# A change to a kernel

A Trainium2 kernel in raw Bass. Each change is traced through the code before it is run; then its result is given, and at the end why.

## The inputs

The reference program's inputs, by name, type and shape:

~~~text
x: float32 [3125, 64]
src: int32 [100000]
dst: int32 [100000]
edge_attr_32: float32 [100000, 32]
L1_gnn_We: float32 [32, 64]
L1_gnn_be: float32 [64]
L1_gnn_W1: float32 [64, 64]
L1_gnn_b1: float32 [64]
L1_gnn_gamma: float32 [64]
L1_gnn_beta: float32 [64]
L1_gnn_W2: float32 [64, 64]
L1_gnn_b2: float32 [64]
L2_gnn_W: float32 [64, 64]
L2_gnn_b: float32 [64]
L2_gnn_Wr: float32 [64, 64]
L2_gnn_br: float32 [64]
L3_gnn_W: float32 [64, 256]
L3_gnn_att_src: float32 [1, 4, 64]
L3_gnn_att_dst: float32 [1, 4, 64]
L3_gnn_bias: float32 [64]
~~~

## The kernel

This version passes the check below. Parts that the changes do not touch are left out, as marked.

~~~python
from contextlib import ExitStack
import concourse.bass as bass
from concourse import mybir
ALU = mybir.AluOpType
ACT = mybir.ActivationFunctionType
AX = mybir.AxisListType.X
F32 = mybir.dt.float32
F16 = mybir.dt.float16
BF16 = mybir.dt.bfloat16
I32 = mybir.dt.int32
P = 128
LO = 2048.0
class Count:
    def __init__(self, eng, sem):
        self.eng, self.sem, self.n, self.base = eng, sem, 0, 0
    def add(self, ins):
        ins.then_inc(self.sem, 1)
        self.n += 1
        return ins
    def here(self):
        self.eng.wait_ge(self.sem, self.base + self.n)
    def loop(self, i, per):
        self.base, self.n0, self.per = i * per, self.n, per
    def end(self, times):
        assert self.n - self.n0 == self.per, (self.n - self.n0, self.per)
        self.base, self.n = 0, self.n0 + self.per * times
def gnn_kernel(nc, x, dst, edges, We, be, W1, b1, gamma, beta, W2, b2, Wl, bl, Wr, br, Wg, att_s, att_d, bias_g, out):
    N, D = x.shape
    E = dst.shape[0]
    DE = edges.shape[1] - 2
    T = -(-N // P)
    W = 13
    K = 4
    WG = 11
    G = 22
    SLOT = P * K
    NW = W * WG * G
    ROW = 160
    R = E // ROW
    NC = WG * K
    KEY = T * W
    EC = DE + 2
    H = att_s.shape[1]
    TP = T * P
    BL = [(t, min(4, T - t)) for t in range(0, T, 4)]
    NB = len(BL)
    HOPS = 10
    EPS = 1e-5
    LAST = N - (T - 1) * P
    XS = 256.0
    S1 = D + 1
    RB = 5
    RING = 3
    PART = ((0, 0, 6), (1, 2, 6), (1, 6, 13), (2, 5, 13), (3, 9, 13))
    NODES = ((0, 6), (2, 13), (5, 13), (9, 13))
    ODD = [T * (b_ - a_) // 2 * 2 + 1 for a_, b_ in NODES]
    OK = [0, 152, 428, 630, 732]
    AE = DE + 1
    GE = 125
    GC = E // GE
    BIG = 3e38
    GS = H * D + H
    WIDEST = 16.0
    STEEP = 2.0 ** 40
    MOST = 2048.0
    with ExitStack() as ctx:
        def sb(name, shape, dt):
            return ctx.enter_context(nc.sbuf_tensor(name, shape, dt))
        def ps(name, shape, dt=F32):
            return ctx.enter_context(nc.psum_tensor(name, shape, dt))
        def sem(name):
            return ctx.enter_context(nc.semaphore(name))
        starts_d = nc.dram_tensor("starts_d", (256,), I32)
        C = sb("C", [P, T, TP], F16)
        eaT = sb("eaT", [65, TP], F32)
        starts_row = sb("starts_row", [1, 256], I32)
        dego = sb("dego", [P, T], F32)
# ... lines 78 to 80 left out
        ident16 = sb("ident16", [P, P], F16)
# ... lines 82 to 97 left out
        onesP = sb("onesP", [P, 1], F32)
        chk = sb("chk", [P, 2], F32)
        chk1 = sb("chk1", [1, 8], F32)
        flag = sb("flag", [1, 2], I32)
        sd = sb("sd", [P, 4], F32)
        with ExitStack() as built:
            def bb(name, shape, dt):
                return built.enter_context(nc.sbuf_tensor(name, shape, dt))
            iota_p = bb("iota_p", [P, P, K], F16)
            iota_key = bb("iota_key", [P, KEY + 1], F16)
            iota_j = bb("iota_j", [P, W, NC], F16)
            woff = bb("woff", [P, WG, K], F32)
            with ExitStack() as search:
                def tb(name, shape, dt):
                    return search.enter_context(nc.sbuf_tensor(name, shape, dt))
# ... lines 113 to 120 left out
            ohp = bb("ohp", [P, RING, P, K], F16)
            ohk = bb("ohk", [P, RING, OK[K]], F16)
            ohj = bb("ohj", [P, W, NC], F16)
            ohj32 = bb("ohj32", [P, 2, W, NC], F32)
            ki = bb("ki", [P, 2, WG, K], I32)
            key = bb("key", [P, 2, WG, K], F32)
            pl16 = bb("pl16", [P, 2, WG, K], F16)
            dl16 = bb("dl16", [P, WG, K], F16)
            dacc = bb("dacc", [P, T, 3 * W], F32)
        xs = sb("xs", [P, T, D], F32)
        with ExitStack() as layers:
            def lb(name, shape, dt):
                return layers.enter_context(nc.sbuf_tensor(name, shape, dt))
            GH = lb("GH", [P, 2, T, 2 * D], F16)
            plo = lb("plo", [P, 2, 4, D], F32)
            S = lb("S", [P, 2, 4, D], F32)
            V = lb("V", [P, 2, 4, D], F32)
# ... lines 138 to 142 left out
        F = sb("F", [P, T, 4 * S1], F16)
        acc = sb("acc", [P, T, D], F32)
        nadS = sb("nadS", [P, 4 * P], F32)
        Mr = sb("Mr", [P, RB, 4 * P], F16)
# ... lines 147 to 161 left out
        def gb(n, dt):
            a = place[0]
            place[0] += n * (1 if dt == F16 else 2)
            place[0] += place[0] % 2
            v_ = Cs[:, a:a + n * (1 if dt == F16 else 2)]
            return v_ if dt == F16 else v_.bitcast(dt)
# ... lines 168 to 193 left out
        gh_d = nc.dram_tensor("gh_d", (TP, 2 * D), F16).ap()
        ts_d = nc.dram_tensor("ts_d", (TP, GS), F32).ap()
        td_d = nc.dram_tensor("td_d", (TP, 2 * H), F32).ap()
        bank = ps("bank", [P, 8, 512])
        pk = [bank[:, i] for i in range(RING)]
        pea = [bank[:, 4 + i] for i in range(2)]
# ... lines 200 to 203 left out
        s_iota = sem("s_iota")
# ... lines 205 to 211 left out
        s_ki = sem("s_ki")
        s_pl = sem("s_pl")
        s_next = sem("s_next")
        s_ones1 = sem("s_ones1")
        s_ohj = sem("s_ohj")
        s_ohj32 = sem("s_ohj32")
        s_dacc = sem("s_dacc")
        s_oh = sem("s_oh")
        s_ohused = sem("s_ohused")
        s_evict = sem("s_evict")
        s_chk = sem("s_chk")
        s_chks = sem("s_chks")
# ... lines 224 to 233 left out
        AGO = WG
        HALVES = ((0, 6), (6, WG))
        THREES = ((0, 3), (3, 6), (6, 9), (9, WG))
        def back(w):
            return RING if w >= RING else max(k for k in range(WG) if k % RING == w) * -1 + WG + w
        def by_act(b, t):
            return t % 5 != 3 if b < NB - 1 else t % 2 == 0
        STEPS = sum(by_act(b, t) for b in range(NB) for t in range(T))
        def gathered(kk, i=None):
            return (g_gath[2 + (kk - 8) // 4], (kk - 8) % 4) if i is None else (g_gath[kk], i)
# ... lines 244 to 254 left out
        g_pad = sem("g_pad")
# ... lines 256 to 326 left out
        s_degacc = sem("s_degacc")
# ... lines 328 to 332 left out
        def _(sp):
            sp.dma_start(fs[0:1, 0:R].bitcast(I32), dst.rearrange("(r c) -> c r", c=ROW)[0:1, :], allow_slow_non_contiguous=True).then_inc(s_first, 16)
            sp.wait_ge(s_start, 1)
            sp.dma_start(starts_d.ap().rearrange("(p b) -> p b", b=2), st_i[:]).then_inc(s_startd, 16)
            sp.wait_ge(s_startd, 16)
            sp.dma_start(starts_row[:], starts_d.ap()[None, :]).then_inc(s_startrow, 16)
            sp.wait_ge(s_startrow, 16)
            def load_half(g, par, half):
                w0, w1_ = HALVES[half]
                _, begins = nc.values_load_multi_w_load_instructions(
                    starts_row[0:1, bass.ds(g * WG + w0, w1_ - w0)], engines=[mybir.EngineType.SP], min_val=0, max_val=E,
                    skip_runtime_bounds_check_because="the starts are counts, and were held to E on the chip, and SLOT edges of zeros follow the last one")
                for w, s in enumerate(begins):
                    sp.dma_start(raw[:, par, w0 + w], edges[bass.ds(s, SLOT), :].rearrange("(k p) c -> p k c", p=P)).then_inc(s_raw[par], 16)
            for g in range(2):
                for half in range(2):
                    load_half(g, g, half)
            with sp.Fori(0, G // 2 - 1) as i:
                for par in range(2):
                    g = i * 2 + (2 + par)
                    for half in range(2):
                        sp.wait_ge(s_ohused, i * (2 * WG) + (par * WG + HALVES[half][1] + AGO))
                        load_half(g, par, half)
            sp.wait_ge(s_degacc, 1)
            sp.wait_ge(s_ohused, G * WG + AGO)
            sp.wait_ge(s_eaev, G)
# ... lines 359 to 361 left out
            for e, a_ in enumerate((att_s, att_d)):
                sp.dma_start(att[:, e], a_.to_broadcast([D, H, D])).then_inc(s_x, 16)
            sp.wait_ge(s_flag, 1)
            dense = sp.value_load(flag[0:1, 0:1], min_val=0, max_val=1)
            def chunks(scan):
                with sp.Fori(0, GC) as ch:
                    sp.wait_ge(g_done, scan * GC + (ch + 1))
                    sp.dma_start(g_raw[0:GE, :], edges[bass.ds(ch * GE, GE), :]).then_inc(g_load, 16)
# ... lines 370 to 372 left out
            def general_hop(kk, par):
                with sp.If(dense == 0):
                    sp.wait_ge(s_gh, kk * NB + NB)
                    sp.dma_start(gh_d.rearrange("(t p) c -> p t c", p=P), GH[:, par]).then_inc(g_tab, 16)
                    sp.wait_ge(g_tab, kk * 16 + 16)
                    sp.sem_inc(g_pad, 1)
                    chunks(kk + 1)
# ... lines 380 to 410 left out
        def _(pool):
            pool.memset(ones[:], 1.0).then_inc(s_ones, 1)
            pool.memset(onesP[:], 1.0).then_inc(s_ones, 1)
            pool.memset(ident[:], 0.0).then_inc(s_g, 1)
            pool.memset(eps_c[:], EPS).then_inc(s_cst, 1)
            pool.wait_ge(s_g, 1)
            pool.affine_select(out=ident[:], in_=ident[:], compare_op=ALU.not_equal, fill=1.0, base=0, pattern=[[-1, P]], channel_multiplier=1).then_inc(s_cst, 1)
            pool.wait_ge(s_cst, 2)
            pool.tensor_copy(ident16[:], ident[:]).then_inc(s_cst, 1)
            pool.iota(wlo[:], pattern=[[W, 2]], base=0, channel_multiplier=2 * W, allow_small_or_imprecise_dtypes=True).then_inc(s_iota, 1)
            pool.iota(iota_p[:], pattern=[[1, P], [0, K]], base=0, channel_multiplier=0, allow_small_or_imprecise_dtypes=True).then_inc(s_iota, 1)
            pool.iota(iota_key[:], pattern=[[1, KEY + 1]], base=0, channel_multiplier=0, allow_small_or_imprecise_dtypes=True).then_inc(s_iota, 1)
            pool.iota(iota_j[:], pattern=[[1, W], [0, NC]], base=0, channel_multiplier=0, allow_small_or_imprecise_dtypes=True).then_inc(s_iota, 1)
            pool.iota(woff[:], pattern=[[W, WG], [0, K]], base=0, channel_multiplier=0, allow_small_or_imprecise_dtypes=True).then_inc(s_iota, 1)
            pool.wait_ge(s_rowidx, 1)
            for b in range(2):
                pool.indirect_dma_start(out=rows_i[:, b, :], out_offset=None, in_=dst.rearrange("(r c) -> r c", c=ROW),
                                        in_offset=bass.IndirectOffsetOnAxis(ap=row_i[:, b:b + 1], axis=0)).then_inc(s_rows, 16)
            pool.memset(C[:, :, NW:TP], 0.0).then_inc(s_iota, 1)
            pool.memset(eaT[:, NW:TP], 0.0).then_inc(s_iota, 1)
            pool.memset(dacc[:], 0.0).then_inc(s_iota, 1)
            pool.wait_ge(s_iota, 8)
            def next_keys(i, k):
                pool.wait_ge(s_ki, i * 2 + (k + 1))
                pool.sem_inc(g_pad, 1)
                pool.tensor_scalar(woff[:], woff[:], float(W * WG), None, ALU.add).then_inc(s_next, 1)
                pool.memset(raw[:, k % 2].bitcast(F32)[:, :, :, 1:2], 1.0).then_inc(s_ones1, 1)
            def out_degrees(i, k, piece):
                w0, w1_ = THREES[piece]
                n_ = (w1_ - w0) * W
                pool.wait_ge(s_evict, i * (2 * WG) + (k * WG + w1_ + AGO))
                pool.sem_inc(g_pad, 1)
                pool.wait_ge(s_dacc, i * (2 * len(THREES)) + (k * len(THREES) + piece + 1))
                pool.tensor_tensor(dacc[:, :, 0:n_], dacc[:, :, 0:n_], C[:, :, bass.ds(i * (2 * WG * W) + (k * WG + w0) * W, n_)], ALU.add).then_inc(s_dacc, 1)
            def degrees_group(i, k, more):
                for piece in range(len(THREES)):
                    if more and piece == 2:
                        next_keys(i, k + 1)
                    out_degrees(i, k, piece)
            pool.sem_inc(s_dacc, 1)
            next_keys(0, 0)
            with pool.Fori(0, G // 2 - 1) as i:
                for k in range(2):
                    degrees_group(i, k, True)
            degrees_group(G // 2 - 1, 0, True)
            degrees_group(G // 2 - 1, 1, False)
            pool.wait_ge(s_degacc, 1)
            pool.wait_ge(s_ohused, G * WG + AGO)
            pool.wait_ge(s_eaev, G)
            pool.memset(xs[:, T - 1, :], 0.0).then_inc(s_xpad, 1)
            pool.wait_ge(s_x, 64)
            def side(kk, b):
                t0, n = BL[b]
                m = kk * NB + b
                pool.wait_ge(s_xcu, m + (1 + (b == 0)))
                pool.tensor_tensor(xc[:, b % 2, 0:n, :], xs[:, t0:t0 + n, :], nrm[:, 3, t0:t0 + n, None].to_broadcast([P, n, D]), ALU.mult).then_inc(s_xc, 1)
            pool.wait_ge(s_flag, 1)
            dense = pool.value_load(flag[0:1, 0:1], min_val=0, max_val=1)
            def general_consts(done):
                pool.iota(g_iota, pattern=[[1, TP]], base=0, channel_multiplier=0, allow_small_or_imprecise_dtypes=True).then_inc(done, 1)
                pool.iota(g_jid, pattern=[[P, T]], base=0, channel_multiplier=1, allow_small_or_imprecise_dtypes=True).then_inc(done, 1)
                pool.memset(g_zero, 0.0).then_inc(done, 1)
                pool.memset(g_one, 1.0).then_inc(done, 1)
# ... lines 474 to 476 left out
            def general_hop(kk, which):
                with pool.If(dense == 0):
                    pool.wait_ge(g_tab, kk * 16 + 16)
                    pool.sem_inc(g_pad, 1)
                    with pool.Fori(0, GC) as ch:
                        pool.wait_ge(g_load, (kk + 1) * (16 * GC) + (ch * 16 + 16))
                        pool.sem_inc(g_pad, 1)
                        pool.indirect_dma_start(out=g_rows[0:GE, :], out_offset=None, in_=gh_d,
                                                in_offset=bass.IndirectOffsetOnAxis(ap=g_raw[0:GE, 0:1], axis=0)).then_inc(which[0], 16)
# ... lines 486 to 541 left out
        def _(act):
# ... lines 543 to 550 left out
            WL = 14 * 16
            act.wait_ge(s_iota, 8)
            def positions(i, k):
                act.wait_ge(s_ki, i * 2 + (k + 1))
                act.activation(pl16[:, k % 2], ki[:, 1], ACT.Copy).then_inc(s_pl, 1)
            def node_one_hot(i, k):
                act.wait_ge(s_ohj, i * 2 + (k + 1))
                act.activation(ohj32[:, k % 2], ohj[:], ACT.Copy).then_inc(s_ohj32, 1)
            def evict(i, par, w):
                wi = i * (2 * WG) + (par * WG + w)
                act.wait_ge(s_ohused, wi + (AGO + 1))
                act.activation(C[:, :, bass.ds(wi * W, W)], pk[w % RING][:, 0:KEY].rearrange("p (j t) -> p t j", t=T), ACT.Copy).then_inc(s_evict, 1)
            def build_group(i, par, more):
                for w in range(WG):
                    if w >= 1:
                        evict(i, par, w - 1)
                    if more and w == 9:
                        positions(i, par + 1)
                    if more and w == 10:
                        node_one_hot(i, par + 1)
                evict(i, par, WG - 1)
                act.activation(eaT[0:AE, bass.ds((i * 2 + par) * (WG * W), WG * W)], pea[par][0:AE, 0:WG * W], ACT.Copy).then_inc(s_eaev, 1)
            positions(0, 0)
            node_one_hot(0, 0)
# ... lines 575 to 592 left out
            def root(m, n):
                act.wait_ge(s_var, m + 1)
                act.activation(sd[:, 0:n], mv[:, 0:n, 1], ACT.Sqrt, bias=eps_c[:]).then_inc(s_sd, 1)
# ... lines 596 to 606 left out
            def l1_take(b):
                t0, n = BL[b]
                act.wait_ge(s_m7, b + 1)
                act.activation(zT[0:D, b % 2, 0:n * P], bank[0:D, 7, 0:n * P], ACT.Copy).then_inc(s_oT, 1)
            def l1_take2(b):
                t0, n = BL[b]
                act.wait_ge(s_h, b + 1)
                act.activation(eaT[0:D, t0 * P:(t0 + n) * P], bank[0:D, b, 0:n * P], ACT.Identity, bias=vecs[:, 0:1]).then_inc(s_hT, 1)
# ... lines 615 to 631 left out
            def l2_take(b):
                n = BL[b][1]
                act.wait_ge(s_m7, NB + b + 1)
                act.activation(zT[:, b % 2, 0:n * P], bank[:, 7, 0:n * P], ACT.Copy).then_inc(s_oT, 1)
# ... lines 636 to 658 left out
                    def take(b):
                        t0, n = BL[b]
                        act.wait_ge(s_Mu, h * (NB * T) + ((b + 1) * T + RB))
                        act.wait_ge(s_post, h * NB + (b + 1))
                        for jj in range(n):
                            t = t0 + jj
                            act.activation(c2[:, jj], bank[:, t % RB, 4 * S1:6 * S1], ACT.Copy).then_inc(s_c2, 1)
                            act.activation(r1[:, jj], bank[:, t % RB, 0:2 * S1], ACT.Identity, scale=hd[:, 3, t:t + 1]).then_inc(s_c2, 1)
# ... lines 667 to 690 left out
        def _(v):
# ... lines 692 to 697 left out
            v.wait_ge(s_iota, 5)
# ... lines 699 to 717 left out
            def keys(i, k, step):
                par = k % 2
                edge = raw[:, par]
                c.here()
                if step == 0:
                    v.wait_ge(s_raw[par], i * (16 * WG) + 16 * WG * (k // 2 + 1))
                    c.add(v.tensor_scalar(ki[:, 0], edge[:, :, :, 0], 7, None, ALU.arith_shift_right))
                    if k:
                        v.wait_ge(s_next, i * 2 + k)
                    c.add(v.tensor_tensor(dl16[:], edge[:, :, :, 1], woff[:], ALU.subtract))
                    if k:
                        v.wait_ge(s_pl, i * 2 + k)
                    v.tensor_scalar(ki[:, 1], edge[:, :, :, 0], 127, None, ALU.bitwise_and).then_inc(s_ki, 1)
                elif step == 1:
                    c.add(v.scalar_tensor_tensor(key[:, par], dl16[:], float(T), ki[:, 0], ALU.mult, ALU.add))
                else:
                    if k:
                        v.wait_ge(s_ohj32, i * 2 + k)
                    v.tensor_tensor(ohj[:], iota_j[:], dl16[:].rearrange("p w k -> p (w k)")[:, None, :].to_broadcast([P, W, NC]), ALU.is_equal).then_inc(s_ohj, 1)
            def build_group(i, par, more):
                v.wait_ge(s_pl, i * 2 + (par + 1))
                for w in range(WG):
                    r = w % RING
                    v.wait_ge(s_ohused, i * (2 * WG) + (par * WG + w + 1 + AGO - back(w)))
                    v.tensor_tensor(ohp[:, r], iota_p[:], pl16[:, par, w, None, :].to_broadcast([P, P, K]), ALU.is_equal)
                    for k in range(K):
                        a_ = T * NODES[k][0]
                        last = v.tensor_scalar(ohk[:, r, OK[k]:OK[k] + ODD[k]], iota_key[:, a_:a_ + ODD[k]], key[:, par, w, k:k + 1], None, ALU.is_equal)
                    last.then_inc(s_oh, 1)
                    if more and 7 <= w < 10:
                        keys(i, par + 1, w - 7)
# ... lines 749 to 751 left out
            with v.Fori(0, G // 2 - 1) as i:
                c.loop(i, 2 * 3)
# ... lines 754 to 758 left out
            v.wait_ge(s_dacc, G * len(THREES) + 1)
            v.tensor_reduce(dego[:], dacc[:], AX, ALU.add).then_inc(s_degacc, 1)
            v.sem_inc(s_free, NB)
            WL = 14 * 16
# ... lines 763 to 781 left out
            c.here()
            v.tensor_reduce(chk[:, 1:2], small[:, 0:T], AX, ALU.add).then_inc(s_chk, 1)
            v.wait_ge(s_chks, 1)
            c.add(v.tensor_scalar(chk1[:, 0:1], bank[0:1, 7, 256:257], float(E), None, ALU.is_equal))
            c.add(v.tensor_scalar(chk1[:, 1:2], bank[0:1, 7, 257:258], 0.0, None, ALU.is_equal))
            c.here()
            c.add(v.tensor_tensor(chk1[:, 2:3], chk1[:, 0:1], chk1[:, 1:2], ALU.mult))
            c.here()
            v.tensor_copy(flag[:, 0:1], chk1[:, 2:3]).then_inc(s_flag, 1)
            v.wait_ge(s_flag, 1)
            dense = v.value_load(flag[0:1, 0:1], min_val=0, max_val=1)
            def ends(done, n_):
                for e in range(2):
                    last = v.tensor_copy(g_sd[0:GE, e:e + 1], g_raw[0:GE, e:e + 1])
                    last.then_inc(done, 1)
# ... lines 797 to 817 left out
            def general_hop(kk):
                with v.If(dense == 0):
                    with v.Fori(0, GC) as ch:
                        v.wait_ge(g_load, (kk + 1) * (16 * GC) + (ch * 16 + 16))
                        v.wait_ge(g_done, (kk + 1) * GC + (ch + 1))
                        v.tensor_copy(g_sd[0:GE, 1:2], g_raw[0:GE, 1:2]).then_inc(g_vH, 1)
                        v.wait_ge(g_vH, kk * GC + (ch + 1))
                        v.tensor_scalar(g_ohd[0:GE, :], g_iota[0:GE, :], g_sd[0:GE, 1:2], None, ALU.is_equal).then_inc(g_oh, 1)
# ... lines 826 to 838 left out
            def cols(row, t0, n):
                return nrm[:, row, t0:t0 + n, None].to_broadcast([P, n, D])
            def split(src, par, t0, n):
                c.here()
                c.add(v.tensor_scalar(GH[:, par, t0:t0 + n, 0:D], src, 1.0 / LO, None, ALU.mult))
                c.here()
                v.scalar_tensor_tensor(GH[:, par, t0:t0 + n, D:2 * D], GH[:, par, t0:t0 + n, 0:D], -LO, src, ALU.mult, ALU.add).then_inc(s_gh, 1)
# ... lines 846 to 851 left out
            def high(b, n):
                return bank[:, b, 0:n * 2 * D].rearrange("p (t c) -> p t c", c=2 * D)[:, :, 0:D]
            def sums(kk, b, frees):
                t0, n = BL[b]
                v.wait_ge(s_plo, kk * NB + (b + 1))
                c.here()
                ins = v.tensor_tensor(S[:, b % 2, 0:n, :], high(b, n), plo[:, b % 2, 0:n, :], ALU.add)
                if frees:
                    ins.then_inc(s_free, 1)
                    v.wait_ge(s_free, kk * NB + (NB + b + 1))
                else:
                    c.add(ins)
                    c.here()
                return S[:, b % 2, 0:n, :]
            def l0_block(kk, b, par):
                t0, n = BL[b]
                s_ = sums(kk, b, True)
                c.add(v.tensor_tensor(s_, s_, cols(2, t0, n), ALU.mult))
                c.here()
                v.wait_ge(s_xc, kk * NB + (b + 1))
                v.wait_ge(s_gh, kk * NB + (NB + b - 1 + (b == 0)))
                v.tensor_tensor(V[:, b % 2, 0:n, :], s_, xc[:, b % 2, 0:n, :], ALU.add).then_inc(s_xcu, 1)
                v.wait_ge(s_xcu, kk * NB + (b + 3))
                split(V[:, b % 2, 0:n, :], par, t0, n)
# ... lines 876 to 1174 left out
        def _(pe):
# ... lines 1176 to 1180 left out
            pe.wait_ge(s_iota, 8)
            pe.wait_ge(s_cst, 3)
            with pe.Fori(0, G // 2) as i:
                for par in range(2):
                    g = i * 2 + par
                    pe.wait_ge(s_ohj32, g + 1)
                    pe.wait_ge(s_ones1, g + 1)
                    for w in range(WG):
                        wi = g * WG + w
                        r = w % RING
                        pe.wait_ge(s_oh, wi + 1)
                        pe.wait_ge(s_evict, wi + (1 + AGO - back(w)))
                        if w == 0:
                            pe.matmul(pea[par][0:AE, 0:3 * (TP - NW)].rearrange("p (a j) -> p a j", a=3), ident16[:, 0:AE], C[:, 0:3, NW:TP], start=True, stop=False)
                        for q_, (k, j0, j1) in enumerate(PART):
                            o = OK[k] + T * (j0 - NODES[k][0])
                            pe.matmul(pk[r][:, T * j0:T * j1], ohp[:, r, :, k], ohk[:, r, o:o + T * (j1 - j0)], start=q_ == 0, stop=q_ == len(PART) - 1)
                        for k, (j0, j1) in enumerate(NODES):
                            last = pe.matmul(pea[par][0:AE, w * W + j0:w * W + j1], raw[:, par].bitcast(F32)[:, w, k, 1:], ohj32[:, par, j0:j1, w * K + k], start=False, stop=w == WG - 1 and k == K - 1)
                        last.then_inc(s_ohused, 1)
            WL = 14 * 16
            pe.wait_ge(s_w, WL)
            pe.wait_ge(s_eaev, G)
            pe.wait_ge(s_degacc, 1)
            pe.wait_ge(s_cst, 3)
            for t in range(T):
                pe.matmul(bank[:, 7, t:t + 1], eaT[0:AE, t * P:(t + 1) * P], row0, start=t == 0, stop=False)
            pe.matmul(bank[:, 7, P:P + D], wlr[:], ident[0:D, 0:D], start=False, stop=True).then_inc(s_t7, 1)
            pe.wait_ge(s_chk, 1)
            pe.matmul(bank[0:1, 7, 256:258], onesP[:], chk[:], start=True, stop=True).then_inc(s_chks, 1)
            pe.wait_ge(s_flag, 1)
            dense = pe.value_load(flag[0:1, 0:1], min_val=0, max_val=1)
            def zeros(banks, cols_, start, sem_=None):
                for b_ in banks:
                    last = pe.matmul(bank[:, b_, 0:cols_], g_zero[0:1, 0:P], g_zero[0:1, 0:cols_], start=start, stop=not start)
                    if sem_ is not None:
                        last.then_inc(sem_, 1)
                return last
# ... lines 1219 to 1279 left out
            def l1_sum(b):
                t0, n = BL[b]
                pe.wait_ge(s_o, b + 1)
                if b >= 1:
                    pe.wait_ge(s_oT, b)
                pe.matmul(bank[0:D, 7, 0:n * P], weS[:], eaT[0:AE, t0 * P:(t0 + n) * P], start=True, stop=False)
                for j in range(n):
                    last = pe.matmul(bank[0:D, 7, j * P:(j + 1) * P], z[:, b % 2, j, 0:D], ident[:], start=False, stop=j == n - 1)
                last.then_inc(s_m7, 1)
            def l1_up(b):
                t0, n = BL[b]
                pe.wait_ge(s_oT, b + 1)
                pe.matmul(bank[0:D, b, 0:n * P], w1[:], zT[0:D, b % 2, 0:n * P], start=True, stop=True).then_inc(s_h, 1)
            def after1(b):
                if b >= 1:
                    l1_sum(b - 1)
                if b >= 2:
                    l1_up(b - 2)
# ... lines 1298 to 1308 left out
            def l2_turn(b):
                n = BL[b][1]
                pe.wait_ge(s_o, NB + b + 1)
                pe.wait_ge(s_xc, 9 * NB + b + 1)
                pe.wait_ge(s_oT, NB + b)
                for j in range(n):
                    last = pe.matmul(bank[:, 7, j * P:(j + 1) * P], z[:, b % 2, j, :], ident[:], start=j == 0, stop=j == n - 1)
                last.then_inc(s_m7, 1)
            def l2_down(b):
                n = BL[b][1]
                pe.wait_ge(s_oT, NB + b + 1)
                for j in range(n):
                    last = pe.matmul(bank[:, b, j * D:(j + 1) * D], zT[:, b % 2, j * P:(j + 1) * P], wlrT[:], start=j == 0, stop=j == n - 1)
                last.then_inc(s_y, 1)
            def after2(b):
                if b >= 1:
                    l2_turn(b - 1)
                if b >= 2:
                    l2_down(b - 2)
# ... lines 1328 to 1348 left out
            with pe.If(dense3 == 1):
                pe.sem_inc(s_Mu, RB)
                pe.sem_inc(s_nad, 1)
                with pe.Fori(0, H) as h:
# ... lines 1353 to 1361 left out
                    def nad(b):
                        t0, n = BL[b]
                        pe.matmul(bank[:, 5 + b % 2, 0:n * P], wadb[:], eaT[0:D, t0 * P:(t0 + n) * P], start=True, stop=True).then_inc(s_nad, 1)
                    nad(0)
                    nad(1)
                    for b, (t0, n) in enumerate(BL):
                        for jj in range(n):
# ... lines 1369 to 1371 left out
                            if t_ >= RB:
                                pe.wait_ge(s_ring, h * T + (t_ - RB + 2))
                            for t in range(T):
                                pe.matmul(bank[:, t_ % RB, 4 * S1:6 * S1], C[:, t, t_ * P:(t_ + 1) * P], F[:, t, 2 * S1:4 * S1], start=t == 0, stop=t == T - 1)
                        for t in range(T):
                            mi = b * T + t
                            pe.wait_ge(s_M, h * (NB * T) + (mi + 1))
                            for jj in range(n):
                                last = pe.matmul(bank[:, (t0 + jj) % RB, 0:4 * S1], Mr[:, mi % RB, jj * P:(jj + 1) * P], F[:, t, :], start=t == 0, stop=t == T - 1)
# ... lines 1381 to 1410 left out
_INS = ["L1_gnn_We", "L1_gnn_be", "L1_gnn_W1", "L1_gnn_b1", "L1_gnn_gamma", "L1_gnn_beta", "L1_gnn_W2", "L1_gnn_b2",
        "L2_gnn_W", "L2_gnn_b", "L2_gnn_Wr", "L2_gnn_br", "L3_gnn_W", "L3_gnn_att_src", "L3_gnn_att_dst", "L3_gnn_bias"]
_OUTS = [((3125, 64), "float32")]
def kernel(**inputs):
# ... lines 1415 to 1420 left out
    packed = {k: _np.ascontiguousarray(inputs[k]) for k in ("x", "dst")}
    packed["edges"] = _np.concatenate([_np.asarray(inputs["src"])[:, None], _np.asarray(inputs["dst"])[:, None],
                                       _np.asarray(inputs["edge_attr_32"]).view(_np.int32)], axis=1)
    packed["edges"] = _np.concatenate([packed["edges"], _np.zeros((512, packed["edges"].shape[1]), packed["edges"].dtype)], axis=0)
    packed.update({k: _np.ascontiguousarray(inputs[k]) for k in _INS})
    for name, a in packed.items():
        arrays[f"in_{name}_dram"] = a
        args.append(nc.dram_tensor(f"in_{name}_dram", a.shape, _mybir.dt.from_np(a.dtype), kind="ExternalInput").ap())
    for i, (shape, dtype) in enumerate(_OUTS):
        dt = _mybir.dt.from_np(_np.dtype(dtype))
        args.append(nc.dram_tensor(f"out_{i}_dram", shape, dt, kind="ExternalOutput").ap())
# ... lines 1432 to 1436 left out
~~~

## The check

Each version is built for the chip and then run in the instruction-level simulator with its race detector on. The run must end, and the outputs must be finite and agree with the reference within bounds. A version can fail by a data race, a semaphore race, a deadlock, NaN or inf, wrong values, a read of memory that it has not written, or a refusal by the build. The simulator fills memory that was never written with NaN and refuses most reads of bytes that still belong to an earlier tile.

## Change 1, to the kernel above

~~~diff
--- before.py
+++ after.py
@@ -51,10 +51,13 @@
     S1 = D + 1
     RB = 5
     RING = 3
+    SLOTS = 2
     PART = ((0, 0, 6), (1, 2, 6), (1, 6, 13), (2, 5, 13), (3, 9, 13))
     NODES = ((0, 6), (2, 13), (5, 13), (9, 13))
-    ODD = [T * (b_ - a_) // 2 * 2 + 1 for a_, b_ in NODES]
-    OK = [0, 152, 428, 630, 732]
+    WIDE = [(T * (b_ - a_) + 1) // 2 * 2 for a_, b_ in NODES]
+    OK = [sum(WIDE[:k]) for k in range(K + 1)]
+    UNITS = ((0, 3), (3, 6), (6, 9), (9, WG))
+    U = 3
     AE = DE + 1
     GE = 125
     GC = E // GE
@@ -96,16 +99,17 @@
         small = sb("small", [P, 64], F32)
         mv = sb("mv", [P, 4, 2], F32)
         onesP = sb("onesP", [P, 1], F32)
-        chk = sb("chk", [P, 2], F32)
+        chk = sb("chk", [P, 3], F32)
         chk1 = sb("chk1", [1, 8], F32)
         flag = sb("flag", [1, 2], I32)
         sd = sb("sd", [P, 4], F32)
         with ExitStack() as built:
             def bb(name, shape, dt):
                 return built.enter_context(nc.sbuf_tensor(name, shape, dt))
-            iota_p = bb("iota_p", [P, P, K], F16)
-            iota_key = bb("iota_key", [P, KEY + 1], F16)
+            iota_p = bb("iota_p", [P, P], F16)
+            iota_key = bb("iota_key", [P, OK[K]], F16)
             iota_j = bb("iota_j", [P, W, NC], F16)
+            iota_t = bb("iota_t", [P, T, NC], F16)
             woff = bb("woff", [P, WG, K], F32)
             with ExitStack() as search:
                 def tb(name, shape, dt):
@@ -118,15 +122,17 @@
                 rows_i = tb("rows_i", [P, 2, ROW], I32)
                 st_i = tb("st_i", [P, 2], I32)
             raw = bb("raw", [P, 2, WG, K, EC], I32)
-            ohp = bb("ohp", [P, RING, P, K], F16)
-            ohk = bb("ohk", [P, RING, OK[K]], F16)
+            ohp = bb("ohp", [P, SLOTS * U, K, P], F16)
+            ohk = bb("ohk", [P, SLOTS * U, OK[K]], F16)
             ohj = bb("ohj", [P, W, NC], F16)
             ohj32 = bb("ohj32", [P, 2, W, NC], F32)
+            oht = bb("oht", [P, 2, T, NC], F16)
             ki = bb("ki", [P, 2, WG, K], I32)
-            key = bb("key", [P, 2, WG, K], F32)
-            pl16 = bb("pl16", [P, 2, WG, K], F16)
+            key2 = bb("key2", [P, 2, WG, K, 2], F16)
+            pl2 = bb("pl2", [P, 2, WG, K, 2], F16)
             dl16 = bb("dl16", [P, WG, K], F16)
-            dacc = bb("dacc", [P, T, 3 * W], F32)
+            kt1 = bb("kt1", [P, WG, K], F16)
+            tv16 = bb("tv16", [P, WG, K], F16)
         xs = sb("xs", [P, T, D], F32)
         with ExitStack() as layers:
             def lb(name, shape, dt):
@@ -196,6 +202,7 @@
         td_d = nc.dram_tensor("td_d", (TP, 2 * H), F32).ap()
         bank = ps("bank", [P, 8, 512])
         pk = [bank[:, i] for i in range(RING)]
+        pdeg = bank[:, 3]
         pea = [bank[:, 4 + i] for i in range(2)]
         pf = bank[:, 6:8].rearrange("p a b -> p (a b)")
         s_first = sem("s_first")
@@ -210,13 +217,14 @@
         s_startrow = sem("s_startrow")
         s_raw = [sem(f"s_raw{i}") for i in range(2)]
         s_ki = sem("s_ki")
+        s_kt = sem("s_kt")
         s_pl = sem("s_pl")
-        s_next = sem("s_next")
         s_ones1 = sem("s_ones1")
         s_ohj = sem("s_ohj")
         s_ohj32 = sem("s_ohj32")
-        s_dacc = sem("s_dacc")
+        s_oht = sem("s_oht")
         s_oh = sem("s_oh")
+        s_deg = sem("s_deg")
         s_ohused = sem("s_ohused")
         s_evict = sem("s_evict")
         s_chk = sem("s_chk")
@@ -233,7 +241,6 @@
         g_gath = [sem(f"g_gath{j}") for j in range(4)]
         AGO = WG
         HALVES = ((0, 6), (6, WG))
-        THREES = ((0, 3), (3, 6), (6, 9), (9, WG))
         def back(w):
             return RING if w >= RING else max(k for k in range(WG) if k % RING == w) * -1 + WG + w
         def by_act(b, t):
@@ -351,10 +358,9 @@
                 for par in range(2):
                     g = i * 2 + (2 + par)
                     for half in range(2):
-                        sp.wait_ge(s_ohused, i * (2 * WG) + (par * WG + HALVES[half][1] + AGO))
+                        sp.wait_ge(s_ohused, i * (2 * WG) + (par * WG + HALVES[half][1]))
                         load_half(g, par, half)
             sp.wait_ge(s_degacc, 1)
-            sp.wait_ge(s_ohused, G * WG + AGO)
             sp.wait_ge(s_eaev, G)
             sp.wait_ge(s_xpad, 1)
             sp.dma_start(xs[:, 0:T - 1, :], x[0:(T - 1) * P, :].rearrange("(t p) d -> p t d", p=P)).then_inc(s_x, 16)
@@ -418,9 +424,11 @@
             pool.wait_ge(s_cst, 2)
             pool.tensor_copy(ident16[:], ident[:]).then_inc(s_cst, 1)
             pool.iota(wlo[:], pattern=[[W, 2]], base=0, channel_multiplier=2 * W, allow_small_or_imprecise_dtypes=True).then_inc(s_iota, 1)
-            pool.iota(iota_p[:], pattern=[[1, P], [0, K]], base=0, channel_multiplier=0, allow_small_or_imprecise_dtypes=True).then_inc(s_iota, 1)
-            pool.iota(iota_key[:], pattern=[[1, KEY + 1]], base=0, channel_multiplier=0, allow_small_or_imprecise_dtypes=True).then_inc(s_iota, 1)
+            pool.iota(iota_p[:], pattern=[[1, P]], base=0, channel_multiplier=0, allow_small_or_imprecise_dtypes=True).then_inc(s_iota, 1)
+            for k in range(K):
+                pool.iota(iota_key[:, OK[k]:OK[k + 1]], pattern=[[1, WIDE[k]]], base=T * NODES[k][0], channel_multiplier=0, allow_small_or_imprecise_dtypes=True).then_inc(s_iota, 1)
             pool.iota(iota_j[:], pattern=[[1, W], [0, NC]], base=0, channel_multiplier=0, allow_small_or_imprecise_dtypes=True).then_inc(s_iota, 1)
+            pool.iota(iota_t[:], pattern=[[1, T], [0, NC]], base=1, channel_multiplier=0, allow_small_or_imprecise_dtypes=True).then_inc(s_iota, 1)
             pool.iota(woff[:], pattern=[[W, WG], [0, K]], base=0, channel_multiplier=0, allow_small_or_imprecise_dtypes=True).then_inc(s_iota, 1)
             pool.wait_ge(s_rowidx, 1)
             for b in range(2):
@@ -428,34 +436,8 @@
                                         in_offset=bass.IndirectOffsetOnAxis(ap=row_i[:, b:b + 1], axis=0)).then_inc(s_rows, 16)
             pool.memset(C[:, :, NW:TP], 0.0).then_inc(s_iota, 1)
             pool.memset(eaT[:, NW:TP], 0.0).then_inc(s_iota, 1)
-            pool.memset(dacc[:], 0.0).then_inc(s_iota, 1)
-            pool.wait_ge(s_iota, 8)
-            def next_keys(i, k):
-                pool.wait_ge(s_ki, i * 2 + (k + 1))
-                pool.sem_inc(g_pad, 1)
-                pool.tensor_scalar(woff[:], woff[:], float(W * WG), None, ALU.add).then_inc(s_next, 1)
-                pool.memset(raw[:, k % 2].bitcast(F32)[:, :, :, 1:2], 1.0).then_inc(s_ones1, 1)
-            def out_degrees(i, k, piece):
-                w0, w1_ = THREES[piece]
-                n_ = (w1_ - w0) * W
-                pool.wait_ge(s_evict, i * (2 * WG) + (k * WG + w1_ + AGO))
-                pool.sem_inc(g_pad, 1)
-                pool.wait_ge(s_dacc, i * (2 * len(THREES)) + (k * len(THREES) + piece + 1))
-                pool.tensor_tensor(dacc[:, :, 0:n_], dacc[:, :, 0:n_], C[:, :, bass.ds(i * (2 * WG * W) + (k * WG + w0) * W, n_)], ALU.add).then_inc(s_dacc, 1)
-            def degrees_group(i, k, more):
-                for piece in range(len(THREES)):
-                    if more and piece == 2:
-                        next_keys(i, k + 1)
-                    out_degrees(i, k, piece)
-            pool.sem_inc(s_dacc, 1)
-            next_keys(0, 0)
-            with pool.Fori(0, G // 2 - 1) as i:
-                for k in range(2):
-                    degrees_group(i, k, True)
-            degrees_group(G // 2 - 1, 0, True)
-            degrees_group(G // 2 - 1, 1, False)
+            pool.wait_ge(s_iota, 11)
             pool.wait_ge(s_degacc, 1)
-            pool.wait_ge(s_ohused, G * WG + AGO)
             pool.wait_ge(s_eaev, G)
             pool.memset(xs[:, T - 1, :], 0.0).then_inc(s_xpad, 1)
             pool.wait_ge(s_x, 64)
@@ -549,10 +531,14 @@
             for j_, i_ in enumerate((b1, gamma, beta)):
                 act.dma_start(vecs[:, j_:j_ + 1], i_[:, None]).then_inc(s_w, 16)
             WL = 14 * 16
-            act.wait_ge(s_iota, 8)
+            act.wait_ge(s_iota, 11)
             def positions(i, k):
+                par = k % 2
+                act.wait_ge(s_kt, i * 2 + (k + 1))
+                act.activation(kt1[:], ki[:, 0], ACT.Identity, bias=onesP[:]).then_inc(s_pl, 1)
                 act.wait_ge(s_ki, i * 2 + (k + 1))
-                act.activation(pl16[:, k % 2], ki[:, 1], ACT.Copy).then_inc(s_pl, 1)
+                act.activation(pl2[:, par], ki[:, 1, :, :, None].to_broadcast([P, WG, K, 2]), ACT.Copy).then_inc(s_pl, 1)
+                act.activation(raw[:, par].bitcast(F32)[:, :, :, 1], ki[:, 1], ACT.Identity, bias=onesP[:], scale=0.0).then_inc(s_ones1, 1)
             def node_one_hot(i, k):
                 act.wait_ge(s_ohj, i * 2 + (k + 1))
                 act.activation(ohj32[:, k % 2], ohj[:], ACT.Copy).then_inc(s_ohj32, 1)
@@ -564,9 +550,9 @@
                 for w in range(WG):
                     if w >= 1:
                         evict(i, par, w - 1)
-                    if more and w == 9:
+                    if more and w == 4:
                         positions(i, par + 1)
-                    if more and w == 10:
+                    if more and w == 8:
                         node_one_hot(i, par + 1)
                 evict(i, par, WG - 1)
                 act.activation(eaT[0:AE, bass.ds((i * 2 + par) * (WG * W), WG * W)], pea[par][0:AE, 0:WG * W], ACT.Copy).then_inc(s_eaev, 1)
@@ -695,7 +681,7 @@
             c.here()
             v.tensor_scalar(first_f, first_f, 0.0, None, ALU.add).then_inc(s_firstf, 1)
             v.wait_ge(s_firstb, 1)
-            v.wait_ge(s_iota, 5)
+            v.wait_ge(s_iota, 9)
             c.add(v.tensor_copy(fb[:], pf[:, 0:R]))
             c.here()
             for b in range(2):
@@ -721,43 +707,55 @@
                 c.here()
                 if step == 0:
                     v.wait_ge(s_raw[par], i * (16 * WG) + 16 * WG * (k // 2 + 1))
-                    c.add(v.tensor_scalar(ki[:, 0], edge[:, :, :, 0], 7, None, ALU.arith_shift_right))
                     if k:
-                        v.wait_ge(s_next, i * 2 + k)
+                        v.wait_ge(s_ones1, i * 2 + k)
+                    v.tensor_scalar(ki[:, 0], edge[:, :, :, 0], 7, None, ALU.arith_shift_right).then_inc(s_kt, 1)
                     c.add(v.tensor_tensor(dl16[:], edge[:, :, :, 1], woff[:], ALU.subtract))
-                    if k:
-                        v.wait_ge(s_pl, i * 2 + k)
                     v.tensor_scalar(ki[:, 1], edge[:, :, :, 0], 127, None, ALU.bitwise_and).then_inc(s_ki, 1)
                 elif step == 1:
-                    c.add(v.scalar_tensor_tensor(key[:, par], dl16[:], float(T), ki[:, 0], ALU.mult, ALU.add))
-                else:
+                    v.wait_ge(s_kt, i * 2 + (k + 1))
+                    c.add(v.scalar_tensor_tensor(key2[:, par], dl16[:, :, :, None].to_broadcast([P, WG, K, 2]), float(T), ki[:, 0, :, :, None].to_broadcast([P, WG, K, 2]), ALU.mult, ALU.add))
+                    c.add(v.tensor_scalar(woff[:], woff[:], float(W * WG), None, ALU.add))
                     if k:
                         v.wait_ge(s_ohj32, i * 2 + k)
                     v.tensor_tensor(ohj[:], iota_j[:], dl16[:].rearrange("p w k -> p (w k)")[:, None, :].to_broadcast([P, W, NC]), ALU.is_equal).then_inc(s_ohj, 1)
+                    v.wait_ge(s_pl, i * 4 + (2 * k + 1))
+                    c.add(v.scalar_tensor_tensor(tv16[:], dl16[:], W - 0.5, kt1[:], ALU.is_lt, ALU.mult))
+                else:
+                    if k >= 1:
+                        v.wait_ge(s_ohused, i * (2 * WG) + (k - 1) * WG + AGO)
+                    v.tensor_tensor(oht[:, par], iota_t[:], tv16[:].rearrange("p w k -> p (w k)")[:, None, :].to_broadcast([P, T, NC]), ALU.is_equal).then_inc(s_oht, 1)
+            def pairs(ap, n):
+                return ap.rearrange("p (n e) -> p n e", e=2)[:, None, :, :].to_broadcast([P, n, ap.shape[1] // 2, 2])
+            def build_unit(i, par, u):
+                w0, w1_ = UNITS[u]
+                n = w1_ - w0
+                o = u % SLOTS * U
+                v.wait_ge(s_ohused, i * (2 * WG) + (par * WG + AGO + (UNITS[u - SLOTS][1] if u >= SLOTS else UNITS[u + SLOTS][1] - WG)))
+                for k in range(K):
+                    half = WIDE[k] // 2
+                    v.tensor_tensor(ohk[:, o:o + n, OK[k]:OK[k + 1]].rearrange("p w (n e) -> p w n e", e=2), pairs(iota_key[:, OK[k]:OK[k + 1]], n),
+                                    key2[:, par, w0:w1_, k, None, :].to_broadcast([P, n, half, 2]), ALU.is_equal)
+                v.tensor_tensor(ohp[:, o:o + n].rearrange("p w k (n e) -> p (w k) n e", e=2), pairs(iota_p[:], n * K),
+                                pl2[:, par, w0:w1_].rearrange("p w k e -> p (w k) e")[:, :, None, :].to_broadcast([P, n * K, P // 2, 2]), ALU.is_equal).then_inc(s_oh, 1)
             def build_group(i, par, more):
-                v.wait_ge(s_pl, i * 2 + (par + 1))
-                for w in range(WG):
-                    r = w % RING
-                    v.wait_ge(s_ohused, i * (2 * WG) + (par * WG + w + 1 + AGO - back(w)))
-                    v.tensor_tensor(ohp[:, r], iota_p[:], pl16[:, par, w, None, :].to_broadcast([P, P, K]), ALU.is_equal)
-                    for k in range(K):
-                        a_ = T * NODES[k][0]
-                        last = v.tensor_scalar(ohk[:, r, OK[k]:OK[k] + ODD[k]], iota_key[:, a_:a_ + ODD[k]], key[:, par, w, k:k + 1], None, ALU.is_equal)
-                    last.then_inc(s_oh, 1)
-                    if more and 7 <= w < 10:
-                        keys(i, par + 1, w - 7)
+                v.wait_ge(s_pl, i * 4 + (2 * par + 2))
+                for u in range(len(UNITS)):
+                    build_unit(i, par, u)
+                    if more and u:
+                        keys(i, par + 1, u - 1)
             for step in range(3):
                 keys(0, 0, step)
             c.here()
             with v.Fori(0, G // 2 - 1) as i:
-                c.loop(i, 2 * 3)
+                c.loop(i, 2 * 4)
                 for par in range(2):
                     build_group(i, par, True)
                 c.end(G // 2 - 1)
             build_group(G // 2 - 1, 0, True)
             build_group(G // 2 - 1, 1, False)
-            v.wait_ge(s_dacc, G * len(THREES) + 1)
-            v.tensor_reduce(dego[:], dacc[:], AX, ALU.add).then_inc(s_degacc, 1)
+            v.wait_ge(s_deg, 1)
+            v.tensor_copy(dego[:], pdeg[:, 0:T]).then_inc(s_degacc, 1)
             v.sem_inc(s_free, NB)
             WL = 14 * 16
             v.wait_ge(s_w, WL)
@@ -779,13 +777,17 @@
             c.add(v.tensor_scalar(nrm[:, 2, :], dego[:], 1.0, None, ALU.max))
             c.here()
             c.add(v.tensor_scalar(small[:, 0:T], nrm[:, 3, :], MOST, None, ALU.is_gt))
+            c.add(v.tensor_reduce(chk[:, 2:3], dego[:], AX, ALU.add))
             c.here()
             v.tensor_reduce(chk[:, 1:2], small[:, 0:T], AX, ALU.add).then_inc(s_chk, 1)
             v.wait_ge(s_chks, 1)
             c.add(v.tensor_scalar(chk1[:, 0:1], bank[0:1, 7, 256:257], float(E), None, ALU.is_equal))
             c.add(v.tensor_scalar(chk1[:, 1:2], bank[0:1, 7, 257:258], 0.0, None, ALU.is_equal))
-            c.here()
-            c.add(v.tensor_tensor(chk1[:, 2:3], chk1[:, 0:1], chk1[:, 1:2], ALU.mult))
+            c.add(v.tensor_scalar(chk1[:, 3:4], bank[0:1, 7, 258:259], float(E), None, ALU.is_equal))
+            c.here()
+            c.add(v.tensor_tensor(chk1[:, 4:5], chk1[:, 0:1], chk1[:, 1:2], ALU.mult))
+            c.here()
+            c.add(v.tensor_tensor(chk1[:, 2:3], chk1[:, 4:5], chk1[:, 3:4], ALU.mult))
             c.here()
             v.tensor_copy(flag[:, 0:1], chk1[:, 2:3]).then_inc(s_flag, 1)
             v.wait_ge(s_flag, 1)
@@ -1178,26 +1180,34 @@
             pe.wait_ge(s_ones, 2)
             pe.matmul(pf[:, 0:512], ones[:], first_f[:, 0:512], start=True, stop=True)
             pe.matmul(pf[:, 512:R], ones[:], first_f[:, 512:R], start=True, stop=True).then_inc(s_firstb, 1)
-            pe.wait_ge(s_iota, 8)
+            pe.wait_ge(s_iota, 11)
             pe.wait_ge(s_cst, 3)
+            pe.matmul(pdeg[:, 0:T], ident16[:], C[:, 0, NW:NW + T], start=True, stop=False)
             with pe.Fori(0, G // 2) as i:
                 for par in range(2):
                     g = i * 2 + par
                     pe.wait_ge(s_ohj32, g + 1)
                     pe.wait_ge(s_ones1, g + 1)
+                    pe.wait_ge(s_oht, g + 1)
                     for w in range(WG):
                         wi = g * WG + w
                         r = w % RING
-                        pe.wait_ge(s_oh, wi + 1)
+                        o = w % (SLOTS * U)
+                        if w in [u_[0] for u_ in UNITS]:
+                            pe.wait_ge(s_oh, g * len(UNITS) + ([u_[0] for u_ in UNITS].index(w) + 1))
                         pe.wait_ge(s_evict, wi + (1 + AGO - back(w)))
                         if w == 0:
                             pe.matmul(pea[par][0:AE, 0:3 * (TP - NW)].rearrange("p (a j) -> p a j", a=3), ident16[:, 0:AE], C[:, 0:3, NW:TP], start=True, stop=False)
                         for q_, (k, j0, j1) in enumerate(PART):
-                            o = OK[k] + T * (j0 - NODES[k][0])
-                            pe.matmul(pk[r][:, T * j0:T * j1], ohp[:, r, :, k], ohk[:, r, o:o + T * (j1 - j0)], start=q_ == 0, stop=q_ == len(PART) - 1)
+                            a_ = OK[k] + T * (j0 - NODES[k][0])
+                            pe.matmul(pk[r][:, T * j0:T * j1], ohp[:, o, k], ohk[:, o, a_:a_ + T * (j1 - j0)], start=q_ == 0, stop=q_ == len(PART) - 1)
+                        for k, (j0, j1) in enumerate(NODES):
+                            ch = w * K + k
+                            pe.matmul(pdeg[:, 0:T], ohp[:, o, k], oht[:, par, :, ch], start=False, stop=False)
                         for k, (j0, j1) in enumerate(NODES):
                             last = pe.matmul(pea[par][0:AE, w * W + j0:w * W + j1], raw[:, par].bitcast(F32)[:, w, k, 1:], ohj32[:, par, j0:j1, w * K + k], start=False, stop=w == WG - 1 and k == K - 1)
                         last.then_inc(s_ohused, 1)
+            pe.matmul(pdeg[:, 0:T], ident16[:], C[:, 0, NW:NW + T], start=False, stop=True).then_inc(s_deg, 1)
             WL = 14 * 16
             pe.wait_ge(s_w, WL)
             pe.wait_ge(s_eaev, G)
@@ -1207,7 +1217,7 @@
                 pe.matmul(bank[:, 7, t:t + 1], eaT[0:AE, t * P:(t + 1) * P], row0, start=t == 0, stop=False)
             pe.matmul(bank[:, 7, P:P + D], wlr[:], ident[0:D, 0:D], start=False, stop=True).then_inc(s_t7, 1)
             pe.wait_ge(s_chk, 1)
-            pe.matmul(bank[0:1, 7, 256:258], onesP[:], chk[:], start=True, stop=True).then_inc(s_chks, 1)
+            pe.matmul(bank[0:1, 7, 256:259], onesP[:], chk[:], start=True, stop=True).then_inc(s_chks, 1)
             pe.wait_ge(s_flag, 1)
             dense = pe.value_load(flag[0:1, 0:1], min_val=0, max_val=1)
             def zeros(banks, cols_, start, sem_=None):
@@ -1364,20 +1374,26 @@
                         pe.matmul(bank[:, 5 + b % 2, 0:n * P], wadb[:], eaT[0:D, t0 * P:(t0 + n) * P], start=True, stop=True).then_inc(s_nad, 1)
                     nad(0)
                     nad(1)
+                    def plain(t_, t):
+                        pe.matmul(bank[:, t_ % RB, 4 * S1:6 * S1], C[:, t, t_ * P:(t_ + 1) * P], F[:, t, 2 * S1:4 * S1], start=t == 0, stop=False)
                     for b, (t0, n) in enumerate(BL):
+                        ahead = min(n, 2)
                         for jj in range(n):
                             t_ = t0 + jj
                             if b == 0 and jj == 0:
                                 pe.wait_ge(s_F, h * (2 * NB + 1) + (2 * NB + 1))
                             if t_ >= RB:
                                 pe.wait_ge(s_ring, h * T + (t_ - RB + 2))
-                            for t in range(T):
-                                pe.matmul(bank[:, t_ % RB, 4 * S1:6 * S1], C[:, t, t_ * P:(t_ + 1) * P], F[:, t, 2 * S1:4 * S1], start=t == 0, stop=t == T - 1)
+                            if jj < ahead:
+                                for t in range(T):
+                                    plain(t_, t)
                         for t in range(T):
                             mi = b * T + t
+                            for jj in range(ahead, n):
+                                plain(t0 + jj, t)
                             pe.wait_ge(s_M, h * (NB * T) + (mi + 1))
                             for jj in range(n):
-                                last = pe.matmul(bank[:, (t0 + jj) % RB, 0:4 * S1], Mr[:, mi % RB, jj * P:(jj + 1) * P], F[:, t, :], start=t == 0, stop=t == T - 1)
+                                last = pe.matmul(bank[:, (t0 + jj) % RB, 0:4 * S1], Mr[:, mi % RB, jj * P:(jj + 1) * P], F[:, t, :], start=False, stop=t == T - 1)
                             last.then_inc(s_Mu, 1)
                         if b + 2 < NB:
                             nad(b + 2)
~~~

### Trace

1. The diff, in order.
   - Constants: SLOTS=2, U=3, even-padded WIDE and OK, and UNITS. ODD goes.
   - `chk` gains a column. `iota_p` and `iota_key` change shape; `iota_t` is new.
   - `ohp` and `ohk` get six slots. `oht`, `key2`, `pl2`, `kt1` and `tv16` arrive; `key`, `pl16` and `dacc` go.
   - PSUM: `pdeg` is bank 3.
   - Semaphores: s_kt, s_oht and s_deg are new; s_next and s_dacc go.
   - SP: the refill wait on s_ohused loses `+ AGO`, and the final s_ohused wait goes.
   - Pool: new iotas, s_iota target 11, degree sums and the ones memset removed.
   - Activation: `positions` writes `kt1`, `pl2` and the ones column of `raw`.
   - Vector: keys, units, the `dego` copy and a third check term.
   - TensorE: degree matmuls into bank 3, a three-column check, and `plain` interleaved with the attention matmuls.

2. Constants. With T=25, WIDE = 150, 276, 200, 100, so OK = 0, 150, 426, 626, 726. The PART slices fit: for k=1, j 6..13 begins at 150+100 and ends at 425. s_iota gets wlo 1, iota_p 1, iota_key 4, iota_j, iota_t and woff 3, and two memsets: 11. Vector waits for 9, the nine iotas. Both counts agree.

3. Are the six slots reused safely? Unit 0 of group 0 waits for s_ohused ≥ 11+9-11 = 9. Unit 2 waits for 11+3, when windows 0..2 are used. Unit 3 waits for 11+6 and writes slots 3 and 4; TensorE reads w=9 at 9%6=3 and w=10 at 4. Group 1, unit 0 waits for 11+11-2 = 20, when windows 0..8 are done. Unit 1 waits for 22, the end of group 0. The term `UNITS[u + SLOTS][1] - WG` closes this.

4. Key buffers. Each `keys` round adds dl16, key2, woff and tv16: four, so eight per trip equals `2 * 4`. s_pl rises twice per group; targets `2*k+1` and `2*par+2` match kt1 and pl2. `ki` is rewritten after s_ones1 ≥ i*2+k, whose increment follows all three of Activation's ki reads. `oht[par]` at k=1 waits for s_ohused i*22+11, the end of group g-2. At k=2 it waits for i*22+22, again the end of g-2. These close.

5. SP refill. `load_half(g, par, half)` with g = i*2+2+par overwrites `raw[:, par]`, which holds group g-2. The new wait is `s_ohused >= i*22 + par*11 + HALVES[half][1]`. What is the starting value of s_ohused? The initial increment is left out, but printed waits fix it. The passing Vector code waits at w=0 for 1+11-back(0), with back(0) = -9+11 = 2, hence 10, before the first s_oh. TensorE cannot count a window before s_oh reaches 1. So at least 10 increments come in advance. `evict` for wi=0 waits for `wi + (AGO + 1)` = 12, meaning first window done, so the advance is 11. The diff leaves those increments and the evict wait alone.

6. Numbers for SP. At i=0, par=0, half 0 the old target was 17: 11 plus windows 0..5. The new target is 6, below the advance of 11. Half 1 needs 11, also met with no window done. At par=1 the targets are 17 and 22: six windows of group 0, then all of group 0, while group 1 is still needed in raw[:, 1]. Middle trip i=5, par=0, half 0: target 116, where 11+110=121 already stands when group 9 is finished; group 10's data sits in raw[:, 0] and none of its windows need be used. Last trip i=9: target 204 against the 215 that stand at the end of group 17, so group 18 may be unused. Every refill is released a whole group too early.

7. Does another wait on SP close it? Between the two prefetched groups and the loop there is none on s_raw, s_ones1, s_eaev or s_ki. `values_load_multi_w_load_instructions` reads starts_row only. So group 2's DMA into raw[:, 0, 0] can be issued while group 0's is in flight, and while Vector reads `edge[:, :, :, 0]`, Activation writes the ones column, and TensorE reads `raw[:, par].bitcast(F32)[:, w, k, 1:]`. The Trainium skill's DMA page says two DMAs through one queue are not ordered, and that only the completion semaphore orders them. Conflicting accesses to raw are unordered.

8. Secondary effect: both batches raise s_raw[0]. Vector's wait for 176 can be met by increments of group 2's DMAs in place of group 0's. That is a semaphore race with the same cause.

9. Bank 3. The opening matmul writes zeros from C[:, 0, 3146:3171], cleared by the Pool memset, with start=True. The later ones add with start=False, and the last signals s_deg. pk uses banks 0..2, pea 4..5 and pf 6..7. No other group in the loop clears bank 3.

10. Attention. `plain(t_, 0)` clears bits in bank t_%5 and writes columns 260:390. The first Mr matmul into 0:260 then finds clear bits and overwrites, as the PSUM page of the Trainium skill states. For jj ≥ 2, plain at t=0 still precedes it. The four tiles of a block lie in different banks, and the s_ring waits stay ahead. No fault here.

11. Remaining places. Operands with four dimensions, such as [P, n, half, 2], are within a tensor's reach. `onesP` is new as an Activation bias; it was memset by Pool before the iotas whose s_iota Activation awaits, and any s_ones wait would be in left-out lines. The chk column 2 is written and counted before s_chk's instruction through c.here(). The total of SBUF cannot be formed.

12. Weighing. The missing AGO lets the very first refill pass at once on any schedule, so the unordered write of raw is certain. The shared s_raw count comes from the same place and could be reported instead, but the memory conflict is the direct one and touches three engines. The forecast is a data race on `raw`, with a semaphore race as runner-up.

Verdict before the run: it fails with a data race (chance of passing: 4 in 100).

### Result

The version failed with a data race.

~~~text
RaceCondition: Single-core race (core 0)
WRITE(raw) without proper synchronization with prior op READ(raw) which is DVE instruction #17, but this WRITE is only synchronized with DVE instructions through #14. The current op is SDMA packets on HWDGE queue of SP (qSPDynamicHW) engines 0,1,2,3,4,5,6,7,8,9,10,11,12,13,14,15 (#25 on engine 0).
Prior Instruction I-2715 : DVE TensorScalarPtr out=[dt.int32@ki_set+44:[[88, 128], [1, 44]]] in=[dt.int32@raw_set:[[2992, 128], [34, 44]], 127] op0=AluOpType.bitwise_and reverse0=False op1=AluOpType.bypass reverse1=False apply_transpose=False is_tensor_scalar_addr=False is_scalar_tensor_tensor=False is_tensor_tensor_scan=False negate_second_output=False  update:S[s_ki]++1
Current Instruction I-253 :  SP DMACopy out=[dt.int32@raw_set:[[2992, 128], [34, 4], [1, 34]], R64[SP_bcreg0_lo:SP_bcreg0_hi]] in=[dt.int32@in_edges_dram_set:R[SP_tmp_251][[34, 128], [4352, 4], [1, 34]], R64[SP_bcreg0_lo:SP_bcreg0_hi]] queue=qSPDynamicHW mode=Copy oob_is_err=True cce_op=AluOpType.bypass single_packet=False ant_dge_precooked=True  update:S[s_raw0]+=16
~~~

## Trying a fix

Steps 5 to 7 found this fault. The message's WRITE(raw) is the SP refill DMA I-253; the READ(raw) is DVE instruction #17, I-2715, computing `ki[:, 1]` with 127, while SP is ordered only through #14. The refill wait needs its `AGO` advance back.

~~~diff
--- before.py
+++ after.py
@@ -359,5 +359,5 @@
                     g = i * 2 + (2 + par)
                     for half in range(2):
-                        sp.wait_ge(s_ohused, i * (2 * WG) + (par * WG + HALVES[half][1]))
+                        sp.wait_ge(s_ohused, i * (2 * WG) + (par * WG + HALVES[half][1] + AGO))
                         load_half(g, par, half)
             sp.wait_ge(s_degacc, 1)
~~~

Targets become 17 and 22, then 28 and 33. TensorE reaches a window only after `s_ones1`, `s_ohj32` and `s_oht`, so earlier readers and the ones write are covered, and each s_raw batch follows its predecessor's use. The main risk is hidden: zero padding gives negative `dl16`, which passes the `is_lt` test and can inflate node 0's degree and fail the third check term, sending the run to the general path. Other counts close. Chance of passing: 80 in 100.

The patched version produced NaN or inf.

~~~text
NonfiniteError: key2 has 19200 nonfinite elements, 50%
~~~

### A second try, on top of the first

The race on `raw` is gone, so the first cause and patch held; a fault it hid now shows. `key2` is F16, where `key` was F32. Its padding edges have dst 0, so `dl16` is -`woff`. Window 241 very likely starts at E, and there `woff` is 241*13 = 3133; -3133*25 = -78325 lies beyond F16 and becomes minus infinity. The counts agree: the `ohk` comparison for k=0 of unit (9, WG) reads 128*2*150 = 38400 elements, and one window of two is 19200, the 50%. The same negative `dl16` also passes `W - 0.5` under `is_lt`, counting padding in node 0's degree. A clamp would leave that second slip. Padding dst 3200 lies beyond the last window's end, 3146, so late windows get small values of at least 54, which match nothing and are cut by `is_lt`.

~~~diff
--- before.py
+++ after.py
@@ -349,5 +349,5 @@
                 _, begins = nc.values_load_multi_w_load_instructions(
                     starts_row[0:1, bass.ds(g * WG + w0, w1_ - w0)], engines=[mybir.EngineType.SP], min_val=0, max_val=E,
-                    skip_runtime_bounds_check_because="the starts are counts, and were held to E on the chip, and SLOT edges of zeros follow the last one")
+                    skip_runtime_bounds_check_because="the starts are counts, and were held to E on the chip, and SLOT edges into no window follow the last one")
                 for w, s in enumerate(begins):
                     sp.dma_start(raw[:, par, w0 + w], edges[bass.ds(s, SLOT), :].rearrange("(k p) c -> p k c", p=P)).then_inc(s_raw[par], 16)
@@ -1438,5 +1438,7 @@
     packed["edges"] = _np.concatenate([_np.asarray(inputs["src"])[:, None], _np.asarray(inputs["dst"])[:, None],
                                        _np.asarray(inputs["edge_attr_32"]).view(_np.int32)], axis=1)
-    packed["edges"] = _np.concatenate([packed["edges"], _np.zeros((512, packed["edges"].shape[1]), packed["edges"].dtype)], axis=0)
+    tail = _np.zeros((512, packed["edges"].shape[1]), packed["edges"].dtype)
+    tail[:, 1] = 3200
+    packed["edges"] = _np.concatenate([packed["edges"], tail], axis=0)
     packed.update({k: _np.ascontiguousarray(inputs[k]) for k in _INS})
     for name, a in packed.items():
~~~

For window 241 the padding gives `dl16` 67 and key 1675, finite and above every `iota_key` value; `ohj` and `oht` get no match either. The printed general-path chunks read only GC*GE edges, so they should not meet the tail. No semaphore count or SBUF size changes. Remaining risks are left-out uses of the padding and the dense tail, now reached for the first time with the new degree check and the interleaved `plain` matmuls; both look sound. Chance of passing: 85 in 100.

The patched version passed the check.

The pass, in the simulator and not on a chip, shows that no `key2` overflow remains and the refills are ordered. The padding patch cures both slips in data, adds no order and gives up no part of the change. That padding inflated node 0's degree was never shown by a run, nor was which path ran. The start of window 241 was a guess at left-out lines. `dl16` is F16, so -3133 is stored as -3132, and the product is -78300, not "-78325"; it still overflows.

## Why change 1 failed

`s_ohused` starts with an advance of AGO = 11. The increment itself is left out, but `act.wait_ge(s_ohused, wi + (AGO + 1))` in `evict` fixes it. A target must include that advance, as `+ AGO` did before the change; without it the first target, 6, is met by the advance alone. This rule comes from the code's count and the first message.

The second fault is one of range: a value formed from padding must fit the dtype that holds it and must fail every test meant to exclude it. Before the change `key` was F32, and the degree sums read C, where a negative key matches nothing. The change made `key2` F16 and tested `dl16` only from above.

A chip could be harmed by the first fault: nothing holds the first refill, so edges still needed by DVE or TensorE can be overwritten. An infinite key equals no `iota_key` value, so the second fault's clearer effect there would be that node 0's inflated degree fails the third check term and sends the run to the general path (not run).

The trace in hindsight. The forecast of a data race was right, and steps 5 to 7 decided it. Step 6 is false in one number: "the 215 that stand at the end of group 17". Eighteen groups give 198 + 11 = 209; the target 204 and the conclusion hold. The advance in step 5 rested on an inference over left-out lines, and the results agree with it. Step 8's shared `s_raw` count (not run) goes with the same wait and is absent from the patched version.

Step 11 is wrong that any `s_ones` wait would be in left-out lines: the diff's context prints `pe.wait_ge(s_ones, 2)`, and `s_firstb` and then `s_kt` carry that order to Activation's first use of `onesP`.

Step 4 was too narrow: "These close" holds for the order around the key buffers, but it checked no value. It missed that the new F16 `key2` overflows on padding, which the first try's run showed, and that negative `dl16` passes `W - 0.5`, which was not run alone. The first try's forecast saw the degree slip but not the overflow.

To carry over. When a change edits a wait on a semaphore that was incremented in advance, subtract the advance from the target and check that the remainder still covers the last read and write of the buffer about to be refilled. When a change narrows a dtype or adds a comparison, put the padding's values through it.
